# A change to a kernel

A Trainium2 kernel in raw Bass. Each change is traced through the code before it is run; then its result is given, and at the end why.

## The inputs

From the reference program:

~~~python
kernel_name = 'mk_lm_tower_d4_tok_ids256_r4_a9d2ee'
~~~

The reference program's inputs, by name, type and shape:

~~~text
x: int32 [16, 256]
L0_tok_emb: float32 [50257, 64]
L0_tok_W: float32 [64, 64, 9]
L0_tok_b: float32 [64]
L0_attn_Wq: float32 [64, 64]
L0_attn_Wkv: float32 [128, 64]
L0_attn_Wproj: float32 [64, 64]
L0_attn_bproj: float32 [64]
L0_ffn_route_id: int32 [64]
L0_ffn_Wi: float32 [128, 64]
L0_ffn_bi: float32 [128]
L0_ffn_Wr: float32 [2, 16, 128, 128]
L0_ffn_br: float32 [2, 16, 128]
L0_ffn_Ws: float32 [2, 1, 128, 128]
L0_ffn_bs: float32 [2, 1, 128]
L0_ffn_Wo: float32 [64, 128]
L0_ffn_bo: float32 [64]
L1_attn_Wq: float32 [64, 64]
L1_attn_bq: float32 [64]
L1_attn_Wk: float32 [64, 64]
L1_attn_bk: float32 [64]
L1_attn_Wv: float32 [64, 64]
L1_attn_bv: float32 [64]
L1_attn_Wl: float32 [64, 64]
L1_attn_bl: float32 [64]
L1_attn_gamma: float32 [64]
L1_attn_beta: float32 [64]
L1_ffn_gamma: float32 [64]
L1_ffn_beta: float32 [64]
L1_ffn_Wr: float32 [64, 8]
L1_ffn_br: float32 [8]
L1_ffn_W1: float32 [8, 64, 128]
L1_ffn_b1: float32 [8, 128]
L1_ffn_W2: float32 [8, 128, 64]
L1_ffn_b2: float32 [8, 64]
L2_attn_W_Q: float32 [256, 64]
L2_attn_W_K: float32 [64, 64]
L2_attn_W_V: float32 [64, 64]
L2_attn_wq: float32 [4, 64]
L2_attn_wk: float32 [64]
L2_attn_wv: float32 [64]
L2_attn_Wg0: float32 [64, 128]
L2_attn_bg0: float32 [64]
L2_attn_Wg1: float32 [64, 128]
L2_attn_bg1: float32 [64]
L2_attn_Wout: float32 [64, 128]
L2_attn_bout: float32 [64]
L2_ffn_router_w: float32 [8, 64]
L2_ffn_w1: float32 [8, 64, 64]
L2_ffn_b1: float32 [8, 64]
L2_ffn_w2: float32 [8, 64, 64]
L2_ffn_b2: float32 [8, 64]
L3_attn_h0: float32 [64, 64, 1]
L3_attn_numerators: float32 [2, 64, 64, 8]
L3_attn_denumerator: float32 [64, 64, 8]
L3_ffn_attention_mask: float32 [8, 1, 1, 1024]
L3_ffn_wr: float32 [64, 1]
L3_ffn_br: float32 [1]
L3_ffn_w1: float32 [64, 256]
L3_ffn_b1: float32 [256]
L3_ffn_w2: float32 [256, 64]
L3_ffn_b2: float32 [64]
~~~

## The kernel

This version passes the check below. Parts that the changes do not touch are left out, as marked.

~~~python
from contextlib import ExitStack
import concourse.bass as bass
from concourse import mybir
F32 = mybir.dt.float32
BF16 = mybir.dt.bfloat16
I32 = mybir.dt.int32
ALU = mybir.AluOpType
ACT = mybir.ActivationFunctionType
AX = mybir.AxisListType.X
P = 128
B, T, D = 16, 256, 64
CHUNKS = B // 2
U = T // P
G4 = 2 * U
CW = G4 * D
W = 4
# ... lines 17 to 23 left out
def bcast(ap, axis, n):
    ap = ap.unsqueeze(axis)
    shape = list(ap.shape)
    shape[axis] = n
    return ap.broadcast_to(shape)
def chunk_of(H, it, w):
    return H[:, bass.ds(it * (W * CW) + w * CW, CW)]
def groups(ap):
    return ap.rearrange("p (g f) -> p g f", f=D)
# ... lines 33 to 36 left out
def later(it):
    return not (isinstance(it, int) and it == 0)
# ... lines 39 to 42 left out
def staircase(engine, stages, depth, then=None):
    def one_round(it, ahead):
        for n in range(W - 1, W - 1 + depth):
            staircase_step(stages, it, n)
            if ahead and n >= depth:
                staircase_step(stages, it + 1, n - depth)
            if then:
                then(it, ahead, n)
    for n in range(W - 1):
        staircase_step(stages, 0, n)
    with engine.Fori(0, ITERS - 1) as it:
        one_round(it, True)
    one_round(ITERS - 1, False)
def rouse(nc, C, bank, count):
    for _ in range(count):
        nc.tensor.transpose(bank[:, 0:P], C["ident"], C["ident"])
def ladder(stages, spacing, then=None):
    for n in range(spacing * (CHUNKS - 1) + max(k for k, _ in stages) + 1):
        for k, stage in stages:
            if n >= k and (n - k) % spacing == 0 and (n - k) // spacing < CHUNKS:
                stage((n - k) // spacing)
        if then:
            then(n)
class NormBuffers:
    def __init__(self, nc, ctx, prefix):
        def buf(name, shape):
            return ctx.enter_context(nc.sbuf_tensor(f"{prefix}_{name}", shape, F32))
        n = W * G4
        self.st = buf("halves", [P, n, 6])
        self.gap, self.mean, self.var, self.rstd = (buf(x, [P, n]) for x in ("gap", "mean", "var", "rstd"))
        self.xc, self.xn = buf("xc", [P, W, G4, D]), buf("xn", [P, W, G4, D])
class Norm:
    def __init__(self, nc, prefix, buffers):
        self.S = semaphores(nc, prefix, NORM_SEMAPHORES)
        self.st, self.gap, self.mean, self.var, self.rstd, self.xc, self.xn = (
            buffers.st, buffers.gap, buffers.mean, buffers.var, buffers.rstd, buffers.xc, buffers.xn)
        self.prepared, self.centre_only = False, False
        self.gain, self.eps = 1.0, EPS
def norm_stats(nc, v, S, x_of, N, it):
# ... lines 82 to 96 left out
def norm_rstd(nc, pool, S, C, N, it):
    pool.wait_ge(S["norm_var"], it + 1)
    nc.gpsimd.tensor_tensor(N.rstd[:], N.var[:], C.minus_half[:], ALU.pow).then_inc(S["norm_rstd"], 1)
def norm_centre(nc, v, S, x_of, N, xc):
    for w in range(W):
        nc.vector.tensor_tensor(xc[:, w], x_of(w), bcast(N.mean[:, w * G4:(w + 1) * G4], 2, D), ALU.subtract)\
            .then_inc(S["norm_centred"], 1)
def norm_apply(nc, v, S, x_of, N, xc, xn, it):
    norm_centre(nc, v, S, x_of, N, xc)
    for w in range(W):
        v.wait_ge(S["norm_centred"], it * W + w + 1)
        v.wait_ge(S["norm_rstd"], it + 1)
        nc.vector.tensor_tensor(xn[:, w], xc[:, w], bcast(N.rstd[:, w * G4:(w + 1) * G4], 2, D), ALU.mult)\
            .then_inc(S["normed"], 1)
def prepare_next(nc, v, H, C, stats, apply):
    N, x_of = C.next_norm, lambda w: groups(chunk_of(H, 0, w))
    N.prepared = True
    if stats:
        norm_stats(nc, v, N.S, x_of, N, 0)
    if apply and N.centre_only:
        norm_centre(nc, v, N.S, x_of, N, N.xc)
    elif apply:
        norm_apply(nc, v, N.S, x_of, N, N.xc, N.xn, 0)
def prepare_next_rstd(nc, pool, C):
    norm_rstd(nc, pool, C.next_norm.S, C, C.next_norm, 0)
def token_convolution(nc, H, PS, C, dram):
    with ExitStack() as ctx:
        S = semaphores(nc, "tok",
                        "const ids windows_read winT_low winT_high winT_ps0 winT_ps1 winT2_low winT2_high "
                        "tailT yT_ps yT y_ps h_new")
        sb = lambda name, shape, dt=F32: ctx.enter_context(nc.sbuf_tensor(name, shape, dt))
# ... lines 128 to 138 left out
        def _(sp):
# ... lines 140 to 142 left out
            sp.wait_ge(gathered[1], 16 * G4)
            C.load(sp, "early")
            C.load(sp, "gate")
            sp.wait_ge(gathered[5], 16 * G4)
            C.experts.load(sp, (0, 1))
        @block.gpsimd
        def _(pool):
            nc.gpsimd.memset(C.minus_half[:], -0.5).then_inc(S["const"], 1)
            pool.wait_ge(S["ids"], 16)
            for c in range(CHUNKS):
                if c >= slots:
                    pool.wait_ge(S["windows_read"], c - slots + 1)
                for g in range(G4):
                    at = c * G4 + g
                    nc.gpsimd.indirect_dma_start(
                        win[:, c % slots, g, :], None, dram["emb"],
                        bass.IndirectOffsetOnAxis(ap=ids[:, at:at + 1], axis=0)).then_inc(gathered[c], 16)
# ... lines 160 to 162 left out
        def _(pe):
            ident = C["ident"]
            pe.wait_ge(C.sem("base"), C.count("base"))
            def turn_windows(c, r):
                w = c % W
                if r == 0:
                    pe.wait_ge(gathered[c], 16 * G4)
                    if c >= W:
                        pe.wait_ge(S["h_new"], c - W + 1)
# ... lines 172 to 198 left out
            def turn_y(c):
                w = c % W
                pe.wait_ge(S["yT"], c + 1)
                for u in range(U):
                    at = slice(u * P, (u + 1) * P)
                    ins = nc.tensor.transpose(PS[w][:, 0, at], yT[:, w, at], ident)
                ins.then_inc(S["y_ps"], 1)
            ladder([(34, lambda c: turn_windows(c, 0)), (52, lambda c: turn_windows(c, 1)), (71, turn_tails),
                    (82, convolve), (117, turn_y)], 22)
        @block.scalar
        def _(act):
            def copy_windows(c, r):
                w = c % W
                act.wait_ge(S["winT_ps1"] if r else S["winT_ps0"], c + 1)
                nc.scalar.copy(winT[:, w, 2 * r + 1, :], PS[w][:, 1, :]).then_inc(S["winT2_high"] if r else S["winT_high"], 1)
            def copy_tails(c):
                act.wait_ge(S["windows_read"], c + 1)
                nc.scalar.copy(tailT[:, c % W], PS[c % W][:, 0, 0:U * P]).then_inc(S["tailT"], 1)
            def copy_y(c):
                act.wait_ge(S["yT_ps"], c + 1)
                nc.scalar.copy(yT[:, c % W, :], PS[c % W][:, 1, 0:U * P]).then_inc(S["yT"], 1)
            ladder([(39, lambda c: copy_windows(c, 0)), (57, lambda c: copy_windows(c, 1)), (74, copy_tails),
                    (103, copy_y)], 22)
        @block.vector
        def _(v):
# ... lines 224 to 228 left out
            def add_bias(c):
                v.wait_ge(S["y_ps"], c + 1)
                nc.vector.tensor_tensor(groups(H[:, c * CW:(c + 1) * CW]), groups(PS[c % W][:, 0, 0:CW]),
                                        bcast(C["tok_b"], 1, G4), ALU.add).then_inc(S["h_new"], 1)
            def then(n):
                if n == 215:
                    v.wait_ge(S["h_new"], W)
                    prepare_next(nc, v, H, C, True, False)
                if n == 240:
                    prepare_next(nc, v, H, C, False, True)
            ladder([(39, lambda c: copy_windows(c, 0)), (57, lambda c: copy_windows(c, 1)), (119, add_bias)], 22, then)
            v.wait_ge(S["h_new"], CHUNKS)
# ... lines 241 to 392 stand in the diff
SEGS = 2 * T // SEG
RW = 2 * HID + 2
class Experts:
    def __init__(self, nc, ctx, dram):
        self.nc, self.dram = nc, dram
        self.route = ctx.enter_context(nc.sbuf_tensor("rff_route", [1, CHUNKS * SEGS], I32))
        self.routed = ctx.enter_context(nc.sbuf_tensor("rff_routed", [P, CHUNKS, SEGS, RW], F32))
        self.route_loaded = ctx.enter_context(nc.semaphore("rff_route_loaded"))
        self.loaded = [ctx.enter_context(nc.semaphore(f"rff_loaded{c}")) for c in range(CHUNKS)]
        self.shared = ctx.enter_context(nc.sbuf_tensor("rff_shared", [P, 2 * HID], F32))
# ... lines 403 to 407 left out
    def load(self, sp, chunks):
        sp.wait_ge(self.route_loaded, 16)
        for c in chunks:
            for j in range(SEGS):
                at = c * SEGS + j
                e = sp.value_load(self.route[0:1, at:at + 1], min_val=0, max_val=EXPERTS - 1)
                sp.dma_start(self.routed[:, c, j, :], self.dram["routed"][bass.ds(e * P, P), :]).then_inc(self.loaded[c], 16)
    def add_shared(self, engine, add, c):
        engine.wait_ge(self.shared_ready, 1)
        engine.wait_ge(self.loaded[c], 16 * SEGS)
        w = self.routed[:, c, :, 0:2 * HID]
        add(w, w, bcast(self.shared[:], 1, SEGS), ALU.add).then_inc(self.added[c], 1)
    def add_bias(self, nc, C, c):
        nc.gpsimd.tensor_tensor(self.bias[:, c], self.routed[:, c, :, 2 * HID:].rearrange("p j l -> p l j"),
                                bcast(C["rff_bs"], 2, SEGS), ALU.add).then_inc(self.added[c], 1)
def routed_ffn(nc, H, PS, C, dram):
    with ExitStack() as ctx:
        S = semaphores(nc, "rff",
                        "h_new z0_ps z1_ps z0 z1 o_ps xT_ps xT hid_ps h0 h1 h2 oT_ps oT")
        sb = lambda name, shape, dt=F32: ctx.enter_context(nc.sbuf_tensor("rff_" + name, shape, dt))
        N, xc, xn = C.norm, C.norm.xc, C.norm.xn
        S.update(N.S)
        bias = C.experts.bias
        xT = sb("xT", [P, W, U * P])
        hT = [sb(f"hT{l}", [P, W, 2 * T]) for l in range(3)]
        oT = sb("oT", [P, W, T])
        routed = C.experts.routed
        block = ctx.enter_context(nc.Block())
# ... lines 436 to 441 stand in the diff
            pool.wait_ge(C.sem("early"), C.count("early"))
            if not N.prepared:
                norm_rstd(nc, pool, S, C, N, 0)
            for c in range(CHUNKS // 2 + 1, CHUNKS):
                pool.wait_ge(C.experts.loaded[c], 16 * SEGS)
                C.experts.add_bias(nc, C, c)
            C.experts.add_shared(pool, nc.gpsimd.tensor_tensor, CHUNKS // 2 + 1)
            norm_rstd(nc, pool, S, C, N, 1)
            prepare_next_rstd(nc, pool, C)
        @block.vector
        def _(v):
            v.wait_ge(C.sem("early"), C.count("early"))
            for c in range(CHUNKS // 2 + 2, CHUNKS):
                C.experts.add_shared(v, nc.vector.tensor_tensor, c)
            def normalise(it):
                norm_stats(nc, v, S, hx(it), N, it)
                norm_apply(nc, v, S, hx(it), N, xc, xn, it)
            def one_round(it, ahead):
                for l in range(2):
                    for w in range(W):
                        v.wait_ge(C.experts.added[it * W + w], 2)
                        v.wait_ge(S["z0_ps"] if l == 0 else S["z1_ps"], it * W + w + 1)
                        z = hT[l + 1][:, w].rearrange("p (j n) -> p j n", n=SEG)
                        nc.vector.tensor_tensor(z, PS[w][:, l, :].rearrange("p (j n) -> p j n", n=SEG),
                                                bcast(bias[:, it * W + w, l, :], 2, SEG), ALU.add)\
                            .then_inc(S["z0"] if l == 0 else S["z1"], 1)
                    if l == 0 and ahead:
                        normalise(it + 1)
                    elif l == 0:
                        prepare_next(nc, v, H, C, True, True)
                for w in range(W):
                    v.wait_ge(S["o_ps"], it * W + w + 1)
                    x = hx(it)(w)
                    nc.vector.tensor_tensor(x, x, groups(PS[w][:, 1, 0:CW]), ALU.add).then_inc(S["h_new"], 1)
                v.wait_ge(S["h_new"], it * W + W)
            if not N.prepared:
# ... lines 478 to 481 left out
        def _(act):
            act.wait_ge(C.sem("early"), C.count("early"))
            with act.Fori(0, ITERS) as it:
                for w in range(W):
                    act.wait_ge(S["xT_ps"], it * W + w + 1)
                    nc.scalar.copy(xT[:, w], PS[w][:, 0, 0:U * P]).then_inc(S["xT"], 1)
# ... lines 488 to 502 left out
        def _(pe):
            ident = C["ident"]
            first = C["rff_wi"]
            pe.wait_ge(C.sem("early"), C.count("early"))
            for it in range(ITERS):
                for w in range(W):
                    pe.wait_ge(S["normed"], it * W + w + 1)
# ... lines 510 to 512 left out
                    ins.then_inc(S["xT_ps"], 1)
                for w in range(W):
                    pe.wait_ge(S["xT"], it * W + w + 1)
                    if it:
                        pe.wait_ge(S["h_new"], (it - 1) * W + w + 1)
# ... lines 518 to 521 left out
                for l in range(2):
                    for w in range(W):
                        pe.wait_ge(S["h0"] if l == 0 else S["h1"], it * W + w + 1)
                        pe.wait_ge(C.experts.added[it * W + w], 2)
# ... lines 526 to 545 left out
def batchnorm_attention(nc, H, PS, C, dram):
    with ExitStack() as ctx:
        S = semaphores(nc, "bna",
                        "zeros h_plus_x bn_var bn_rstd v_ps v score_ps top bound probT_ps probT_low inv out_ps "
                        "scaled attn FT no_sum lower_sum halves aggregated sum1_ps sum1_moved sum2 sum2_ps spread_ps "
                        "bn_mean bn_gap bn_spread bn_gain centred y_ps h_new xT_ps xT qk_ps qk prob probT_high aT_ps aT attnT_ps y")
        sb = lambda name, shape, dt=F32: ctx.enter_context(nc.sbuf_tensor("bna_" + name, shape, dt))
        N, xc, xn = C.norm, C.norm.xc, C.norm.xn
        S.update(N.S)
        xT = sb("xT", [P, W, U * P])
# ... lines 556 to 559 left out
        inv = sb("inv", [P, W, 4])
        prob = sb("prob", [P, W, 4, T])
        probT = sb("probT", [P, W, 2, 2 * T])
        aT = sb("aT", [P, W, T])
# ... lines 564 to 574 left out
        hx = lambda it: (lambda w: groups(chunk_of(H, it, w)))
# ... lines 576 to 583 left out
        def _(pool):
            nc.gpsimd.memset(q[:], 0.0).then_inc(S["zeros"], 1)
            nc.gpsimd.memset(v[:], 0.0).then_inc(S["zeros"], 1)
            def add_x(it):
                for w in range(W):
                    pool.wait_ge(S["normed"], it * W + w + 1)
                    x = hx(it)(w)
                    nc.gpsimd.tensor_tensor(x, x, xn[:, w], ALU.add).then_inc(S["h_plus_x"], 1)
# ... lines 592 to 601 left out
        def _(vec):
            vec.wait_ge(S["zeros"], 2)
            vec.wait_ge(C.sem("early"), C.count("early"))
            def add_bv(it, w):
                vec.wait_ge(S["v_ps"], it * W + w + 1)
# ... lines 607 to 615 left out
            def bounds(it, w):
                vec.wait_ge(S["top"], it * W + w + 1)
                nc.vector.tensor_scalar(top[:, w], top[:, w], -1.0 / D, None, ALU.mult).then_inc(S["bound"], 1)
            def copy_probT(it, w):
                vec.wait_ge(S["probT_ps"], it * W + w + 1)
                nc.vector.tensor_copy(probT[:, w, 0, :], PS[w][:, 0, :]).then_inc(S["probT_low"], 1)
                nc.vector.reciprocal(inv[:, w], total[:, w]).then_inc(S["inv"], 1)
            def scale_rows(it, w):
                vec.wait_ge(S["inv"], it * W + w + 1)
# ... lines 625 to 642 left out
            stages = [(5, scale_rows), (5, add_bl), (3, copy_probT), (2, row_tops), (2, bounds), (1, add_bv),
                      (6, channel_sums)]
            nc.vector.memset(running[:, 0:1], 0.0).then_inc(S["lower_sum"], 1)
            def then(it, ahead, n):
                if ahead and n == 4:
                    norm_stats(nc, vec, S, hx(it + 1), N, it + 1)
                if ahead and n == 5:
                    vec.wait_ge(S["h_plus_x"], it * W + W)
                    norm_apply(nc, vec, S, hx(it + 1), N, xc, xn, it + 1)
# ... lines 652 to 686 left out
            for c in range(CHUNKS):
                at = slice(c * CW, (c + 1) * CW)
                vec.wait_ge(S["y_ps"], c + 1)
                nc.vector.tensor_tensor(H[:, at], H[:, at], y_banks[c % 3], ALU.add).then_inc(S["h_new"], 1)
                if c + W < CHUNKS:
                    centre_channels(c + W)
                if c == W:
                    vec.wait_ge(S["h_new"], W)
# ... lines 695 to 697 left out
        def _(act):
            act.wait_ge(S["zeros"], 2)
            act.wait_ge(C.sem("early"), C.count("early"))
            def copy_xT(it, w):
                act.wait_ge(S["xT_ps"], it * W + w + 1)
                nc.scalar.copy(xT[:, w], PS[w][:, 0, 0:U * P]).then_inc(S["xT"], 1)
# ... lines 704 to 711 left out
            def exponentials(it, w):
                act.wait_ge(S["bound"], it * W + w + 1)
                for s in range(4):
                    ins = nc.scalar.activation(prob[:, w, s, :], PS[w][:, s // 2, (s % 2) * T:(s % 2 + 1) * T],
                                               ACT.Exp, bias=top[:, w, s:s + 1], scale=1.0 / D,
                                               accum_out=total[:, w, s:s + 1])
                ins.then_inc(S["prob"], 1)
# ... lines 719 to 721 left out
            def copy_aT(it, w):
                act.wait_ge(S["aT_ps"], it * W + w + 1)
                nc.scalar.copy(aT[:, w], PS[w][:, 0, 0:T]).then_inc(S["aT"], 1)
# ... lines 725 to 727 left out
            stages = [(6, copy_FT), (4, copy_aT), (3, copy_probT), (2, exponentials), (1, add_bqk), (0, copy_xT)]
# ... lines 729 to 738 left out
        def _(pe):
            ident = C["ident"]
            pe.wait_ge(C.sem("base"), C.count("base"))
            pe.wait_ge(C.sem("early"), C.count("early"))
            def turn_x(it, w):
                pe.wait_ge(S["normed"], it * W + w + 1)
                if later(it):
                    pe.wait_ge(S["FT"], it * W + (w + 1 - W))
                for u in range(U):
                    ins = nc.tensor.transpose(PS[w][:, 0, u * P:(u + 1) * P],
                                              xn[:, w, 2 * u:2 * u + 2, :].rearrange("p g f -> p (g f)"), ident)
                ins.then_inc(S["xT_ps"], 1)
            def queries_keys_values(it, w):
                pe.wait_ge(S["xT"], it * W + w + 1)
                nc.tensor.matmul(PS[w][:, 0, 0:T], C["bna_wq"], xT[:, w], start=True, stop=True)
                nc.tensor.matmul(PS[w][:, 0, T:2 * T], C["bna_wk"], xT[:, w], start=True, stop=True)\
                    .then_inc(S["qk_ps"], 1)
                for u in range(U):
                    ins = nc.tensor.matmul(PS[w][:, 1, u * P:(u + 1) * P], xT[:, w, u * P:(u + 1) * P], C["bna_wv"],
                                           start=True, stop=True)
                ins.then_inc(S["v_ps"], 1)
# ... lines 760 to 797 left out
            stages = [(6, turn_output), (5, output), (4, weigh_values), (3, turn_prob), (2, scores),
# ... lines 799 to 830 left out
PARTS = 3
# ... lines 832 to 843 left out
        self.nc, self.v, self.S, self.t = nc, v, S, t
# ... lines 845 to 875 left out
        self.stats, self.apply, self.turn, self.copy, self.logits, self.gate, self.parts, self.expand = (
            stats, apply, turn, copy, logits, gate, parts, expand)
# ... lines 878 to 881 left out
def gelu_moe(nc, H, PS, C, dram, pre, hid, again):
# ... lines 883 to 885 left out
    with ExitStack() as ctx:
        S = semaphores(nc, pre,
                       "y_ps h_plus_x h_new gw_read yT b2_split b2 logit_ps exp gate parts parts_zero identb "
                       "gT_ps gT gelu gate_ps gw sel xT_ps xT hid_ps")
        sb = lambda name, shape, dt=F32: ctx.enter_context(nc.sbuf_tensor(f"{pre}_{name}", shape, dt))
        N, xc, xn = C.norm, C.norm.xc, C.norm.xn
        S.update(N.S)
        xT = sb("xT", [P, CHUNKS * T])
# ... lines 894 to 904 left out
        hx = lambda it: (lambda w: groups(chunk_of(H, it, w)))
# ... lines 906 to 934 left out
        def _(v):
# ... lines 936 to 959 left out
            def ahead(it, i):
# ... lines 961 to 974 left out
            def add_output(pair):
                v.wait_ge(S["y_ps"], pair + 1)
                if not again:
                    v.wait_ge(S["h_plus_x"], 2 * pair + 2)
                x = pair_of(H, pair)
                nc.vector.tensor_tensor(x, x, y_bank[pair % 2], ALU.add).then_inc(S["h_new"], 1)
            v.wait_ge(C.sem(pre), C.count(pre))
            split(S["b2_split"], 0, C[pre + "_b2"], [b2b[:, k, :] for k in range(PARTS)], b2r)
            nc.vector.tensor_copy(identb[:], C["ident"]).then_inc(S["identb"], 1)
# ... lines 984 to 1031 left out
        def _(act):
# ... lines 1033 to 1042 left out
            def exponentials(it):
                act.wait_ge(S["gate"], it * GATE_STEPS + 8)
                nc.scalar.activation(t.e[:], t.m2[:], ACT.Exp).then_inc(S["exp"], 1)
# ... lines 1046 to 1074 left out
        def _(pe):
            ident = C["ident"]
            w1 = C[pre + "_w1"].rearrange("p (s n) -> p s n", s=SL)
            w2 = C[pre + "_w2"].rearrange("p (s f) -> p s f", s=SL)
            def turn_x(it, k):
                for w in (2 * k, 2 * k + 1):
                    pe.wait_ge(S["normed"], it * W + w + 1)
                    if it and k:
                        pe.wait_ge(S["xT"], it * 2 + 1)
                    for u in range(U):
                        at = (w % 2 * U + u) * P
                        ins = nc.tensor.transpose((opening_bank if (it, k) == (0, 1) else ahead_bank)[:, at:at + P],
                                                  xn[:, w, 2 * u:2 * u + 2, :].rearrange("p g f -> p (g f)"), ident)
                ins.then_inc(S["xT_ps"], 1)
# ... lines 1089 to 1186 left out
ROPE = 16
# ... lines 1188 to 1190 left out
BLOCKS = T // BLK
# ... lines 1192 to 1195 left out
def window_attention(nc, H, PS, C, dram):
    with ExitStack() as ctx:
        S = semaphores(nc, "win",
                        "zeros kv_ms kv_rms ms rms roped v pv_ps0 pv_ps1 tables masks mixed_ps mixed squares kv_sums square_sums kv_rmsed rmsed "
                        "rope_terms qT_ps qT score_ps top shifted prob probT_ps probT inv O0 O1 "
                        "back_terms0 back_terms1 turned0 turned1 OT_ps OT y_ps biased h_new xT_ps xT kv_ps kv q_ps kT_ps kT")
        sb = lambda name, shape, dt=F32: ctx.enter_context(nc.sbuf_tensor("win_" + name, shape, dt))
        N, xc, xn = C.norm, C.norm.xc, C.norm.xn
        S.update(N.S)
        xT = sb("xT", [P, W, T])
# ... lines 1206 to 1220 left out
        inv = sb("inv", [P, 2, 2, BLOCKS])
# ... lines 1222 to 1246 left out
        def _(pool):
# ... lines 1248 to 1266 left out
            def add_bias(c):
                pool.wait_ge(S["normed"], c + 1)
                pool.wait_ge(S["mixed"], 2)
                x = x_of(c)
                nc.gpsimd.tensor_tensor(x, x, bcast(obias[:], 1, G4), ALU.add).then_inc(S["biased"], 1)
            def values(c):
                pool.wait_ge(S["roped"], c + 1)
                nc.gpsimd.tensor_tensor(v[:, c % W, :, :, 0:D], qkv[:, c % W, QG + 1::2],
                                        C["win_wv"].unsqueeze(1).unsqueeze(1).broadcast_to([P, U, 2, D]), ALU.mult)\
                    .then_inc(S["v"], 1)
# ... lines 1277 to 1285 left out
            def then(n):
                if n == 96:
                    norm_rstd(nc, pool, S, C, N, 1)
                if n == 600:
                    prepare_next_rstd(nc, pool, C)
# ... lines 1291 to 1293 left out
        def _(vec):
# ... lines 1295 to 1304 left out
            nc.vector.tensor_copy(identb[:], C["ident"]).then_inc(S["masks"], 1)
# ... lines 1306 to 1366 left out
            def add_output(c):
                vec.wait_ge(S["y_ps"], 2 * c + 2)
                vec.wait_ge(S["biased"], c + 1)
                x = H[:, c * CW:(c + 1) * CW].rearrange("p (u h f) -> p u h f", u=U, h=2)
                nc.vector.tensor_tensor(x, x, PS[c % W][:, :, 0:U * D].rearrange("p h (u f) -> p u h f", u=U), ALU.add)\
                    .then_inc(S["h_new"], 1)
            def normalise(c):
# ... lines 1374 to 1384 left out
            def then(n):
                if n == 62:
                    norm_stats(nc, vec, S, lambda w: x_of(W + w), N, 1)
                if n == 588:
                    vec.wait_ge(S["h_new"], W)
                    vec.wait_ge(S["xT_ps"], CHUNKS)
                    prepare_next(nc, vec, H, C, True, False)
                if n == 634:
                    prepare_next(nc, vec, H, C, False, True)
                if n in WIN_PIECES:
                    C.denominators.invert(vec, len(M1_PIECES) + WIN_PIECES.index(n))
# ... lines 1396 to 1400 left out
        def _(act):
            act.wait_ge(C.sem("win"), C.count("win"))
            act.wait_ge(S["zeros"], 5)
            def copy_xT(c):
                act.wait_ge(S["xT_ps"], c + 1)
                nc.scalar.copy(xT[:, c % W], PS[c % W][:, 0, 0:T]).then_inc(S["xT"], 1)
# ... lines 1407 to 1429 left out
            def exponentials(c):
                act.wait_ge(S["shifted"], c + 1)
                nc.scalar.activation(prob[:, c % 2, :, WIN:], e[:, c % 2], ACT.Exp, scale=D ** -0.5)\
                    .then_inc(S["prob"], 1)
# ... lines 1434 to 1445 left out
        def _(pe):
            ident = C["ident"]
            wq, wkv = C["win_qkv"][:, 0:HEADS * D], C["win_qkv"][:, HEADS * D:]
            pe.wait_ge(C.sem("win"), C.count("win"))
            def turn_x(c):
                w = c % W
                pe.wait_ge(S["normed"], c + 1)
                if c == 3:
                    pe.wait_ge(S["mixed"], 2)
                if c >= W:
                    pe.wait_ge(S["h_new"], c - W + 1)
                for u in range(U):
                    ins = nc.tensor.transpose(PS[w][:, 0, u * P:(u + 1) * P],
                                              xn[:, w, 2 * u:2 * u + 2, :].rearrange("p g f -> p (g f)"), ident)
                ins.then_inc(S["xT_ps"], 1)
# ... lines 1461 to 1555 left out
            def then(n):
# ... lines 1557 to 1581 left out
STEP = 512
QUAD = 32
STEPS = D * D // STEP
# ... lines 1585 to 1590 left out
class Denominators:
    def __init__(self, nc, ctx, work, dram):
        self.nc, self.dram = nc, dram
        self.ht = ctx.enter_context(nc.sbuf_tensor("rat_ht", [P, 2, D * D], F32, side="right"))
        self.inv = work.enter_context(nc.sbuf_tensor("rat_inv", [P, STEPS, STEP], F32, side="right"))
# ... lines 1596 to 1601 left out
    def load(self, sp):
        sp.dma_start(self.taps[D:P, :], self.dram["rat_taps"][D:P, :]).then_inc(self.loaded, 16)
# ... lines 1604 to 1626 left out
    def invert(self, v, n):
        s, k = n // 4, n % 4
        at = self.inv[:, s, k * P:(k + 1) * P]
        v.wait_ge(self.power, s + 1)
        self.nc.vector.reciprocal(at, at).then_inc(self.inverted, 1)
# ... lines 1632 to 1634 left out
class Numerators:
# ... lines 1636 to 1640 left out
    def load(self, sp):
        sp.dma_start(self.taps[0:D, :], self.dram["rat_taps"][0:D, :]).then_inc(self.loaded, 16)
def rational_convolution(nc, H, PS, C, dram):
    with ExitStack() as ctx:
        S = semaphores(nc, "rat",
                        "zeros coef_ps terms ht xf_ps xf nyq nyq_done hf_ps bias hf_re hf_im ends prod_ps prod_even "
                        "prod_odd prodT_ps x1 Y out_ps h_new")
        sb = lambda name, shape, dt=F32: ctx.enter_context(nc.sbuf_tensor("rat_" + name, shape, dt))
        N, xc, xn = C.norm, C.norm.xc, C.norm.xn
# ... lines 1650 to 1693 left out
        def _(v):
# ... lines 1695 to 1725 left out
            def normalise(c):
                w = c - W
                at = slice(w * G4, (w + 1) * G4)
                v.wait_ge(S["xf_ps"], w + 1)
                nc.vector.tensor_tensor(xc[:, w], x_of(c), bcast(N.mean[:, at], 2, D), ALU.subtract)\
                    .then_inc(S["norm_centred"], 1)
                v.wait_ge(S["norm_centred"], c + 1)
                v.wait_ge(S["norm_rstd"], 2)
                nc.vector.tensor_tensor(xn[:, w], xc[:, w], bcast(N.rstd[:, at], 2, D), ALU.mult)\
                    .then_inc(S["normed"], 1)
# ... lines 1736 to 1814 left out
        def _(pe):
            ident = C["ident"]
# ... lines 1817 to 1830 left out
            def forward(c):
                pe.wait_ge(S["normed"], c + 1)
# ... lines 1833 to 1899 left out
def depth_ffn(nc, H, PS, C, dram):
    with ExitStack() as ctx:
        S = semaphores(nc, "dep",
                        "stored h_plus_x wb own wn compared rank taken scale y_ps ys h_new xT_ps xT wb_ps hid0_ps "
                        "hid1_ps hid0 hid1 yT_ps yT")
        sb = lambda name, shape, dt=F32: ctx.enter_context(nc.sbuf_tensor("dep_" + name, shape, dt))
        N, xc, xn = C.norm, C.norm.xc, C.norm.xn
        S.update(N.S)
        xT = sb("xT", [P, W, T])
# ... lines 1909 to 1918 left out
        hx = lambda it: (lambda w: groups(chunk_of(H, it, w)))
        @block.sync
        def _(sp):
            ov = C.out.rearrange("(h c) (u p) f -> u h p c f", h=2, u=U)
            hv = H[:].rearrange("p (c u h f) -> p u h c f", c=CHUNKS, u=U, h=2)
            for r in range(ITERS):
                sp.wait_ge(S["h_new"], (r + 1) * W)
# ... lines 1926 to 1931 left out
        def _(pool):
            def add_x(it):
                for w in range(W):
                    pool.wait_ge(S["normed"], it * W + w + 1)
                    x = hx(it)(w)
                    nc.gpsimd.tensor_tensor(x, x, xn[:, w], ALU.add).then_inc(S["h_plus_x"], 1)
# ... lines 1938 to 1943 left out
        def _(v):
            v.wait_ge(C.sem("dep"), C.count("dep"))
            before = C["dep_before"].rearrange("p (u n) -> p u n", u=U)
            def one_round(it, ahead):
# ... lines 1948 to 1951 left out
                    nc.vector.tensor_tensor(own[:, w], wb[:, w], bcast(C["ident"], 1, 2 * U), ALU.mult)\
# ... lines 1953 to 1977 left out
                if ahead:
                    v.wait_ge(S["h_plus_x"], it * W + W)
                    v.wait_ge(S["xT_ps"], it * W + W)
                    norm_apply(nc, v, S, hx(it + 1), N, xc, xn, it + 1)
                v.wait_ge(S["scale"], it + 1)
                for w in range(W):
# ... lines 1984 to 1986 left out
                    nc.vector.tensor_tensor(g4(ys[:, w]), g4(groups(PS[w][:, 1, 0:CW])), s, ALU.mult).then_inc(S["ys"], 1)
                for w in range(W):
# ... lines 1989 to 1991 left out
                    nc.vector.tensor_tensor(x, x, ys[:, w], ALU.add).then_inc(S["h_new"], 1)
                v.wait_ge(S["h_new"], it * W + W)
# ... lines 1994 to 1999 left out
        def _(act):
            act.wait_ge(C.sem("dep"), C.count("dep"))
            with act.Fori(0, ITERS) as it:
                for w in range(W):
                    act.wait_ge(S["xT_ps"], it * W + w + 1)
                    nc.scalar.copy(xT[:, w], PS[w][:, 0, 0:T]).then_inc(S["xT"], 1)
# ... lines 2006 to 2019 left out
        def _(pe):
            ident = C["ident"]
# ... lines 2022 to 2026 left out
            def one_round(it, first):
                for w in range(W):
                    pe.wait_ge(S["normed"], it * W + w + 1)
# ... lines 2030 to 2032 left out
                    ins.then_inc(S["xT_ps"], 1)
                for w in range(W):
                    pe.wait_ge(S["xT"], it * W + w + 1)
# ... lines 2036 to 2058 left out
                for w in range(W):
                    pe.wait_ge(C.sem("base"), C.count("base"))
                    pe.wait_ge(S["yT"], it * W + w + 1)
                    for u in range(U):
                        at = slice(u * P, (u + 1) * P)
                        ins = nc.tensor.transpose(PS[w][:, 1, at], yT[:, w, at], ident)
# ... lines 2065 to 2068 left out
def lay_out(np, x):
    f32 = np.float32
    x = {k: np.asarray(v) for k, v in x.items()}
    def both(w):
        z = np.zeros((2, D, 2, w.shape[1]), w.dtype)
        z[0, :, 0], z[1, :, 1] = w, w
        return z.reshape(2 * D, 2 * w.shape[1])
    def each(w):
        z = np.zeros((2, D, 2, w.shape[1]), w.dtype)
        z[0, :, 0], z[1, :, 1] = w, w
        return z.reshape(2 * D, 2 * w.shape[1])
    def column(b):
        return np.concatenate([b] * (P // b.shape[0]))[:, None]
    def rows(b):
        return np.repeat(b.reshape(1, -1), P, axis=0)
    groups_ = {}
    c = groups_["base"] = {}
    c["ident"] = np.eye(P, dtype=f32)
    taps = x["L0_tok_W"].transpose(2, 1, 0).reshape(KS * D, D)
    main = taps[:KC * P].reshape(KC, P, D).transpose(1, 0, 2).reshape(P, KC * D)
    c["tok_w"] = np.concatenate([main, both(taps[KC * P:])], axis=1)
    c["tok_b"] = rows(x["L0_tok_b"])
    c = groups_["early"] = {}
# ... lines 2092 to 2098 stand in the diff
    c["rff_bs"] = x["L0_ffn_bs"][:, 0].T
    c["rff_bi"], c["rff_bo"] = column(x["L0_ffn_bi"]), column(x["L0_ffn_bo"])
    for k in "qkvl":
        c["bna_w" + k] = both(x["L1_attn_W" + k])
    eye = np.eye(D, dtype=f32)
    lower, upper = np.kron([[1], [0]], np.tile(eye, 2)), np.kron([[0], [1]], np.tile(eye, 2))
    c["bna_halves"] = np.concatenate([lower + upper, upper, lower - upper], axis=1).astype(f32)
    c["bna_bv"], c["bna_bl"] = rows(x["L1_attn_bv"]), rows(x["L1_attn_bl"])
    c["bna_gamma"], c["bna_beta"] = column(x["L1_attn_gamma"]), column(x["L1_attn_beta"])
    c["bna_bq"], c["bna_bk"] = column(x["L1_attn_bq"]), column(x["L1_attn_bk"])
    c = groups_["gate"] = {}
    c["prio"] = rows(np.arange(E8, 0, -1, dtype=f32))
    def lanes(a):
        pad = np.zeros((D - PW, a.shape[1]), f32)
        return np.concatenate([np.tile(a, (PARTS, 1)), pad] * 2)
    c["gmask"] = lanes(np.kron(np.eye(U, dtype=f32), np.ones((E8, 1), f32)))
# ... lines 2115 to 2118 left out
    ):
# ... lines 2120 to 2128 left out
        pick = np.kron(np.eye(E8, dtype=f32), np.ones((1, hid), f32))
# ... lines 2130 to 2132 left out
    qkv = np.concatenate([x["L2_attn_W_Q"], x["L2_attn_W_K"], x["L2_attn_W_V"]])
# ... lines 2134 to 2147 left out
    ones = np.ones((ROPE,), f32)
# ... lines 2149 to 2188 left out
    den = np.concatenate([np.ones((D, D, 1), f32), x["L3_attn_denumerator"]], axis=2)
    num = np.concatenate([np.zeros((D, D, 1), f32), x["L3_attn_numerators"][0]], axis=2)
# ... lines 2191 to 2233 left out
class Packed:
    def __init__(self, nc, ctx, layout, dram):
# ... lines 2236 to 2242 left out
        for group, (width, _) in layout.items():
            if group not in SLOT:
                self.tensors[group] = ctx.enter_context(nc.sbuf_tensor(f"w_{group}", [P, width], F32))[:]
            self.sems[group] = ctx.enter_context(nc.semaphore(f"loaded_{group}"))
    def load(self, sp, group):
        sp.dma_start(self.tensors[group], self.dram["w_" + group]).then_inc(self.sems[group], 16)
# ... lines 2249 to 2258 left out
def tower(nc, dram, layout, out):
    with ExitStack() as ctx:
        H = ctx.enter_context(nc.sbuf_tensor("H", [P, CHUNKS * CW], F32))
        PS = [ctx.enter_context(nc.psum_tensor(f"PS{w}", [P, 2, 512], F32)) for w in range(W)]
        C = Packed(nc, ctx, layout, dram)
        minus_half = ctx.enter_context(nc.sbuf_tensor("minus_half", [P, W * G4], F32))
        C.minus_half = minus_half
        C.out = out
        stages = [
# ... lines 2268 to 2320 left out
~~~

## The check

Each version is built for the chip and then run in the instruction-level simulator with its race detector on. The run must end, and the outputs must be finite and agree with the reference within bounds. A version can fail by a data race, a semaphore race, a deadlock, NaN or inf, wrong values, a read of memory that it has not written, or a refusal by the build. The simulator fills memory that was never written with NaN and refuses most reads of bytes that still belong to an earlier tile. The race detector takes semaphore waits and drains, with what follows from them, as order. Queue order serves between TensorE's matmuls and transposes, except in the row-tile case below; on another engine it does not order a compute instruction's write after an earlier compute instruction's read, whatever the distance. It also counts as data races, when nothing orders them, two engines on one PSUM bank and 32-partition quadrant, reads included; two matmuls from different row tiles of one tiling mode into one bank and quadrant; and two Pool instructions in which different Q7 cores both read or both write the same 16 partitions, the cores being counted from each operand's start partition. A wait on an engine's compute instruction covers its earlier compute instructions. Most reads of SBUF or PSUM bytes last written under another tensor's name are refused, padding included.

## Change 1, to the kernel above

~~~diff
--- before.py
+++ after.py
@@ -241,152 +241,184 @@
 def linear_attention(nc, H, PS, C, dram):
     with ExitStack() as ctx:
         S = semaphores(nc, "lin",
-                        "ones qk_ps neg expneg qk ctx_ps cm attn_ps den inv aT proj_ps proj h_new xT_ps xT v_ps "
+                        "ones qk_ps neg expneg qk ctx_ps cm attn_ps den inv a aT_ps aT proj_ps proj h_new xT_ps xT v_ps "
                         "v1")
         sb = lambda name, shape, dt=F32: ctx.enter_context(nc.sbuf_tensor("lin_" + name, shape, dt))
         N, xc, xn = C.norm, C.norm.xc, C.norm.xn
         S.update(N.S)
+        PARTS_OF = P // 8
+        WIDE = P + PARTS_OF
         xT = sb("xT", [P, W, U, P])
         neg = sb("neg", [P, W, 2, U * P])
         qk = sb("qk", [P, W, 2, U * P])
-        v1 = sb("v1", [P, W, U, 2, P])
-        cm = sb("cm", [P, W, 2, P])
-        num = sb("num", [P, W, U * P])
-        inv = sb("inv", [P, W, U * P])
+        v1 = sb("v1", [P, W, U, WIDE])
+        cm = sb("cm", [P, W, WIDE])
+        den = sb("den", [P, W, U, PARTS_OF])
+        inv = sb("inv", [P, W, U, PARTS_OF])
+        a = sb("a", [P, W, U, P])
         aT = sb("aT", [P, W, U, P])
+        proj = sb("proj", [P, W, U * P])
         block = ctx.enter_context(nc.Block())
         hx = lambda it: (lambda w: groups(chunk_of(H, it, w)))
+        attended = lambda w: PS[w][:, 0, 0:U * WIDE].rearrange("p (u n) -> p u n", u=U)
         @block.sync
         def _(sp):
-            C.experts.load(sp, (2, 3, 4, 5, 6, 7))
+            C.experts.load(sp, (2, 3, 4, 5, 6))
         @block.gpsimd
         def _(pool):
-            nc.gpsimd.memset(v1[:, :, :, 1, :], 1.0).then_inc(S["ones"], 1)
+            nc.gpsimd.memset(v1[:, :, :, P:WIDE], 1.0).then_inc(S["ones"], 1)
             if not N.prepared:
                 norm_rstd(nc, pool, S, C, N, 0)
+            norm_rstd(nc, pool, S, C, N, 1)
             pool.wait_ge(C.sem("early"), C.count("early"))
-            for c in range(CHUNKS // 2):
-                C.experts.add_shared(pool, nc.gpsimd.tensor_tensor, c)
-                C.experts.add_bias(nc, C, c)
-            norm_rstd(nc, pool, S, C, N, 1)
-            for c in range(CHUNKS // 2, CHUNKS // 2 + 1):
+            for c in range(CHUNKS // 2 + 1):
                 C.experts.add_shared(pool, nc.gpsimd.tensor_tensor, c)
                 C.experts.add_bias(nc, C, c)
             prepare_next_rstd(nc, pool, C)
         @block.vector
         def _(v):
+            def normalise(c):
+                w = c - W
+                v.wait_ge(S["norm_centred"], c + 1)
+                v.wait_ge(S["norm_rstd"], 2)
+                v.wait_ge(S["xT_ps"], w + 1)
+                nc.vector.tensor_tensor(xn[:, w], xc[:, w], bcast(N.rstd[:, w * G4:(w + 1) * G4], 2, D), ALU.mult)\
+                    .then_inc(S["normed"], 1)
+            def negative_parts(c):
+                w = c % W
+                v.wait_ge(S["qk_ps"], c + 1)
+                nc.vector.tensor_scalar(neg[:, w], PS[w][:, 0, :].rearrange("p (a n) -> p a n", a=2),
+                                        0.0, None, ALU.min).then_inc(S["neg"], 1)
+            def elu(c):
+                w = c % W
+                v.wait_ge(S["expneg"], c + 1)
+                nc.vector.scalar_tensor_tensor(qk[:, w].rearrange("p a n -> p (a n)"), PS[w][:, 0, :], 0.0,
+                                               neg[:, w].rearrange("p a n -> p (a n)"), ALU.max, ALU.add)\
+                    .then_inc(S["qk"], 1)
+            def mask_context(c):
+                w = c % W
+                v.wait_ge(S["ctx_ps"], c + 1)
+                nc.vector.tensor_tensor(cm[:, w], PS[w][:, 1, 0:WIDE], C["lin_mask"], ALU.mult).then_inc(S["cm"], 1)
+            def divide(c):
+                w = c % W
+                v.wait_ge(S["attn_ps"], c + 1)
+                nc.vector.tensor_scalar(den[:, w], attended(w)[:, :, P:], 1e-6, None, ALU.max).then_inc(S["den"], 1)
+                v.wait_ge(S["den"], c + 1)
+                nc.vector.reciprocal(inv[:, w], den[:, w]).then_inc(S["inv"], 1)
+                v.wait_ge(S["inv"], c + 1)
+                nc.vector.tensor_tensor(a[:, w].rearrange("p u (h d) -> p u h d", d=8),
+                                        attended(w)[:, :, 0:P].rearrange("p u (h d) -> p u h d", d=8),
+                                        bcast(inv[:, w], 3, 8), ALU.mult).then_inc(S["a"], 1)
+            def add_output(c):
+                w = c % W
+                v.wait_ge(S["proj_ps"], c + 1)
+                nc.vector.tensor_tensor(groups(proj[:, w]), groups(PS[w][:, 1, 0:CW]), bcast(C["lin_b"], 1, G4), ALU.add)\
+                    .then_inc(S["proj"], 1)
+                v.wait_ge(S["proj"], c + 1)
+                x = groups(H[:, c * CW:(c + 1) * CW])
+                nc.vector.tensor_tensor(x, x, groups(proj[:, w]), ALU.add).then_inc(S["h_new"], 1)
+            def then(n):
+                if n == 164:
+                    v.wait_ge(S["h_new"], W)
+                    prepare_next(nc, v, H, C, True, False)
+                if n == 252:
+                    prepare_next(nc, v, H, C, False, True)
+                if n % 28 == 22 and n < W * 28:
+                    normalise(W + n // 28)
+            if not N.prepared:
+                norm_stats(nc, v, S, hx(0), N, 0)
+                norm_apply(nc, v, S, hx(0), N, xc, xn, 0)
+            norm_stats(nc, v, S, hx(1), N, 1)
+            norm_centre(nc, v, S, hx(1), N, xc)
             v.wait_ge(S["ones"], 1)
             v.wait_ge(C.sem("early"), C.count("early"))
             nc.vector.tensor_tensor(C.experts.shared[:].rearrange("p (l n) -> p l n", l=2),
                                     C["rff_shared"].rearrange("p (l n) -> p l n", l=2),
                                     bcast(C["ident"], 1, 2), ALU.add).then_inc(C.experts.shared_ready, 1)
-            def negative_parts(it, w):
-                v.wait_ge(S["qk_ps"], it * W + w + 1)
-                nc.vector.tensor_scalar(neg[:, w], PS[w][:, 0, :].rearrange("p (a n) -> p a n", a=2),
-                                        0.0, None, ALU.min).then_inc(S["neg"], 1)
-            def elu(it, w):
-                v.wait_ge(S["expneg"], it * W + w + 1)
-                nc.vector.scalar_tensor_tensor(qk[:, w].rearrange("p a n -> p (a n)"), PS[w][:, 0, :], 0.0,
-                                               neg[:, w].rearrange("p a n -> p (a n)"), ALU.max, ALU.add)\
-                    .then_inc(S["qk"], 1)
-            def mask_context(it, w):
-                v.wait_ge(S["ctx_ps"], it * W + w + 1)
-                nc.vector.tensor_tensor(cm[:, w], PS[w][:, 1, 0:2 * P].rearrange("p (a n) -> p a n", a=2),
-                                        bcast(C["lin_mask"], 1, 2), ALU.mult).then_inc(S["cm"], 1)
-            def bound(it, w):
-                v.wait_ge(S["attn_ps"], it * W + w + 1)
-                nc.vector.tensor_scalar(num[:, w], PS[w][:, 0, U * P:2 * U * P], 1e-6, None, ALU.max)\
-                    .then_inc(S["den"], 1)
-            def invert(it, w):
-                v.wait_ge(S["den"], it * W + w + 1)
-                nc.vector.reciprocal(inv[:, w], num[:, w]).then_inc(S["inv"], 1)
-            def divide(it, w):
-                v.wait_ge(S["inv"], it * W + w + 1)
-                nc.vector.tensor_tensor(aT[:, w].rearrange("p u q -> p (u q)"), PS[w][:, 0, 0:U * P], inv[:, w],
-                                        ALU.mult).then_inc(S["aT"], 1)
-            def add_bias(it, w):
-                v.wait_ge(S["proj_ps"], it * W + w + 1)
-                nc.vector.tensor_tensor(groups(num[:, w]), groups(PS[w][:, 1, 0:CW]), bcast(C["lin_b"], 1, G4), ALU.add)\
-                    .then_inc(S["proj"], 1)
-            def add_output(it, w):
-                v.wait_ge(S["proj"], it * W + w + 1)
-                x = hx(it)(w)
-                nc.vector.tensor_tensor(x, x, groups(num[:, w]), ALU.add).then_inc(S["h_new"], 1)
-            stages = [(5, add_bias), (5, add_output), (4, bound), (4, invert), (4, divide), (3, mask_context),
-                      (2, elu), (1, negative_parts)]
-            def then(it, ahead, n):
-                if not ahead and n in (4, 5):
-                    prepare_next(nc, v, H, C, n == 4, n == 5)
-                if ahead and n == 4:
-                    norm_stats(nc, v, S, hx(it + 1), N, it + 1)
-                if ahead and n == 5:
-                    norm_apply(nc, v, S, hx(it + 1), N, xc, xn, it + 1)
-                if n == 6 + W - 2:
-                    v.wait_ge(S["h_new"], it * W + W)
-            if not N.prepared:
-                norm_stats(nc, v, S, hx(0), N, 0)
-                norm_apply(nc, v, S, hx(0), N, xc, xn, 0)
-            staircase(v, stages, 6, then)
+            ladder([(16, negative_parts), (26, elu), (34, mask_context), (50, divide), (64, add_output)], 28, then)
+            v.wait_ge(S["h_new"], CHUNKS)
         @block.scalar
         def _(act):
-            def copy_xT(it, w):
-                act.wait_ge(S["xT_ps"], it * W + w + 1)
+            def copy_xT(c):
+                w = c % W
+                act.wait_ge(S["xT_ps"], c + 1)
                 nc.scalar.copy(xT[:, w].rearrange("p u q -> p (u q)"), PS[w][:, 0, 0:U * P]).then_inc(S["xT"], 1)
-            def exponentials(it, w):
-                act.wait_ge(S["neg"], it * W + w + 1)
+            def copy_v(c):
+                w = c % W
+                act.wait_ge(S["v_ps"], c + 1)
+                nc.scalar.copy(v1[:, w, :, 0:P], PS[w][:, 1, 0:U * P].rearrange("p (u n) -> p u n", u=U))\
+                    .then_inc(S["v1"], 1)
+            def exponentials(c):
+                w = c % W
+                act.wait_ge(S["neg"], c + 1)
                 nc.scalar.activation(neg[:, w], neg[:, w], ACT.Exp).then_inc(S["expneg"], 1)
-                act.wait_ge(S["v_ps"], it * W + w + 1)
-                nc.scalar.copy(v1[:, w, :, 0, :], PS[w][:, 1, 0:U * P].rearrange("p (u n) -> p u n", u=U))\
-                    .then_inc(S["v1"], 1)
-            stages = [(1, exponentials), (0, copy_xT)]
-            staircase(act, stages, 6)
+            def copy_aT(c):
+                w = c % W
+                act.wait_ge(S["aT_ps"], c + 1)
+                nc.scalar.copy(aT[:, w].rearrange("p u q -> p (u q)"), PS[w][:, 1, 0:U * P]).then_inc(S["aT"], 1)
+            ladder([(3, copy_xT), (19, copy_v), (21, exponentials), (57, copy_aT)], 28)
         @block.tensor
         def _(pe):
             ident = C["ident"]
             pe.wait_ge(C.sem("base"), C.count("base"))
             pe.wait_ge(C.sem("early"), C.count("early"))
-            def turn_x(it, w):
-                pe.wait_ge(S["normed"], it * W + w + 1)
-                if later(it):
-                    pe.wait_ge(S["h_new"], it * W + (w + 1 - W))
+            def turn_x(c):
+                w = c % W
+                pe.wait_ge(S["normed"], c + 1)
+                if c >= W:
+                    pe.wait_ge(S["a"], c - W + 1)
                 for u in range(U):
                     ins = nc.tensor.transpose(PS[w][:, 0, u * P:(u + 1) * P],
                                               xn[:, w, 2 * u:2 * u + 2, :].rearrange("p g f -> p (g f)"), ident)
                 ins.then_inc(S["xT_ps"], 1)
-            def queries_keys_values(it, w):
-                pe.wait_ge(S["xT"], it * W + w + 1)
+            def queries_keys(c):
+                w = c % W
+                pe.wait_ge(S["xT"], c + 1)
                 nc.tensor.matmul(PS[w][:, 0, 0:U * P], C["lin_q"], xT[:, w].rearrange("p u q -> p (u q)"),
                                  start=True, stop=True)
                 for u in range(U):
                     ins = nc.tensor.matmul(PS[w][:, 0, (U + u) * P:(U + u + 1) * P], xT[:, w, u, :], C["lin_k"],
                                            start=True, stop=True)
                 ins.then_inc(S["qk_ps"], 1)
+            def values(c):
+                w = c % W
+                if c >= W:
+                    pe.wait_ge(S["proj"], c - W + 1)
                 for u in range(U):
                     ins = nc.tensor.matmul(PS[w][:, 1, u * P:(u + 1) * P], xT[:, w, u, :], C["lin_v"],
                                            start=True, stop=True)
                 ins.then_inc(S["v_ps"], 1)
-            def context(it, w):
-                pe.wait_ge(S["v1"], it * W + w + 1)
-                pe.wait_ge(S["qk"], it * W + w + 1)
+            def context(c):
+                w = c % W
+                pe.wait_ge(S["v1"], c + 1)
+                pe.wait_ge(S["qk"], c + 1)
+                pe.wait_ge(S["ones"], 1)
                 for u in range(U):
-                    ins = nc.tensor.matmul(PS[w][:, 1, 0:2 * P], qk[:, w, 1, u * P:(u + 1) * P],
-                                           v1[:, w, u].rearrange("p a n -> p (a n)"), start=(u == 0),
-                                           stop=(u == U - 1))
+                    ins = nc.tensor.matmul(PS[w][:, 1, 0:WIDE], qk[:, w, 1, u * P:(u + 1) * P], v1[:, w, u],
+                                           start=(u == 0), stop=(u == U - 1))
                 ins.then_inc(S["ctx_ps"], 1)
-            def attention(it, w):
-                pe.wait_ge(S["cm"], it * W + w + 1)
-                for a in range(2):
-                    ins = nc.tensor.matmul(PS[w][:, 0, a * U * P:(a + 1) * U * P], cm[:, w, a, :], qk[:, w, 0, :],
-                                           start=True, stop=True)
+            def attention(c):
+                w = c % W
+                pe.wait_ge(S["cm"], c + 1)
+                for u in range(U):
+                    ins = nc.tensor.matmul(attended(w)[:, u], qk[:, w, 0, u * P:(u + 1) * P], cm[:, w], start=True,
+                                           stop=True)
                 ins.then_inc(S["attn_ps"], 1)
-            def project(it, w):
-                pe.wait_ge(S["aT"], it * W + w + 1)
+            def turn_attended(c):
+                w = c % W
+                pe.wait_ge(S["a"], c + 1)
+                for u in range(U):
+                    ins = nc.tensor.transpose(PS[w][:, 1, u * P:(u + 1) * P], a[:, w, u, :], ident)
+                ins.then_inc(S["aT_ps"], 1)
+            def project(c):
+                w = c % W
+                pe.wait_ge(S["aT"], c + 1)
                 for u in range(U):
                     ins = nc.tensor.matmul(PS[w][:, 1, u * P:(u + 1) * P], aT[:, w, u, :], C["lin_o"],
                                            start=True, stop=True)
                 ins.then_inc(S["proj_ps"], 1)
-            stages = [(5, project), (4, attention), (3, context), (1, queries_keys_values), (0, turn_x)]
-            staircase(pe, stages, 6)
+            ladder([(55, turn_attended), (0, turn_x), (30, context), (61, project), (8, queries_keys), (15, values),
+                    (46, attention)], 28)
 HID = 128
 EXPERTS = 16
 SEG = 64
@@ -436,6 +468,7 @@
         hx = lambda it: (lambda w: groups(chunk_of(H, it, w)))
         @block.sync
         def _(sp):
+            C.experts.load(sp, (7,))
             C.load(sp, "m1")
         @block.gpsimd
         def _(pool):
@@ -2092,7 +2125,8 @@
     wq, wk, wv = x["L0_attn_Wq"].T, x["L0_attn_Wkv"][:D].T, x["L0_attn_Wkv"][D:].T
     c["lin_q"], c["lin_k"], c["lin_v"], c["lin_o"] = both(wq), both(wk), both(wv), both(x["L0_attn_Wproj"].T)
     c["lin_b"] = rows(x["L0_attn_bproj"])
-    c["lin_mask"] = np.kron(np.eye(P // 8, dtype=f32), np.ones((8, 8), f32))
+    of_part = np.eye(P // 8, dtype=f32)
+    c["lin_mask"] = np.concatenate([np.kron(of_part, np.ones((8, 8), f32)), np.kron(of_part, np.ones((8, 1), f32))], axis=1)
     c["rff_wi"] = np.tile(x["L0_ffn_Wi"].T, (2, 1))
     c["rff_shared"] = x["L0_ffn_Ws"][:, 0].transpose(2, 0, 1).reshape(P, 2 * P)
     c["rff_wo"] = x["L0_ffn_Wo"].T
~~~

### Trace

1. The hunks in order.
 - Semaphores: adds `a` and `aT_ps`; `aT` now belongs to ScalarE.
 - Buffers: PARTS_OF = 16, WIDE = 144. `v1` is [128,4,2,144], `cm` [128,4,144], `den` and `inv` [128,4,2,16]; `a` and `proj` are new, `num` is gone. `attended(w)` is PS[w] bank 0, columns 0:288.
 - Sync: expert load 7 moves from this block to the routed block.
 - Pool: memset of columns 128:144, `norm_rstd(1)` moved early, then experts 0..4.
 - Vector: stats and centring for chunks 4..7 up front, `normalise`, and a ladder with spacing 28 for neg, elu, mask, divide and add.
 - Scalar: ladder of four copies/exps.
 - Tensor: ladder of seven stages; `turn_x` waits on `a`, `values` on `proj`.
 - `lay_out`: `lin_mask` becomes 128 x 144.

2. Shapes and algebra. `context` gives [k feature, 144]: 128 value columns and 16 columns of sum(k). The mask is kron(I16, ones(8,8)) = 128x128 beside kron(I16, ones(8,1)) = 128x16. `attention` uses q [feature, token] as stationary and `cm` as moving, giving [token, 144]: numerators, then one denominator per 8-wide part. `bcast(inv[:, w], 3, 8)` is [128,2,16,8], matching `a` as `(h d)` with d=8. `turn_attended` returns it to [feature, token], which `project` needs. The max with 1e-6 precedes the reciprocal as before. The values agree.

3. Operand legality. 288 fp32 = 1152 bytes, inside a 2 KiB bank. Each VectorE op has at most one PSUM tensor input (`attended` or PS, with SBUF `inv`, mask, `neg` or bias). `a` has three free dims; tensor_tensor takes three 3-D patterns, and in `divide` partition plus three free dims is the same form as the window stage's `add_output` on [P,u,h,f]. The memset is on SBUF. All fp32. Space: the old block took 4+8+8+8+4+4+4+4 = 44 KiB, the new one 4+8+8+4.5+2.25+0.5+0.5+4+4+4 = 39.75 KiB; "early" grows by 64 bytes. No total can be formed for that, and the growth is small.

4. Deadlock. Steps n for chunk c, all +28c: turn_x 0, copy_xT 3, queries_keys 8, values 15, negative_parts 16, copy_v 19, exponentials 21, elu 26, context 30, mask 34, attention 46, divide 50, turn_attended 55, copy_aT 57, project 61, add_output 64. Every wait of one stage on another points to a smaller n. Does reuse break this? turn_x(4) at n=112 needs normed 5 (normalise(4) at n=22) and a 1 (n=50). values(4) at 127 needs proj 1 (64). turn_x(7) at 196 needs normalise(7) at 106. n=164 waits h_new 4, issued at 148. The last n is 7*28+64 = 260, so the hook at 252 runs. No cycle among the ladders.

5. Pool against Vector. Pool does the memset, then waits norm_var 2, which `norm_stats(..., 1)` gives before Vector waits `ones`. Pool then waits shared_ready, which Vector gives before its ladder. `prepare_next_rstd` waits the next norm_var, given at n=164; Vector needs that rstd at n=252. Loads 2..4 come from Sync independently. No cycle.

6. Early overwrite of rstd, mean and xc. Could `norm_rstd(1)` overwrite `rstd` while `norm_apply(0)` reads it? Its wait on norm_var 2 is met by a Vector instruction after those reads, and such a wait covers earlier ones. `norm_centre(1)` writes `xc` shortly after: the reader, `norm_apply(0)`, sits in the token block via `prepare_next(..., False, True)` at n=240, which sets `prepared`. The block boundary separates them; buffers of the token block are freed and reused across engines there. In the unprepared branch only unseen waits in `norm_stats` could order it, but the printed token block prepares `C.next_norm`. `norm_stats` followed at once by `norm_centre` is the routed block's `normalise`, so the mean's read after write has the same adjacency; the body is left out.

7. xn. normalise(4+w) writes `xn[:, w]` after `xT_ps >= w+1`, the end of turn_x(w)'s read, and reads `xc` after norm_centred c+1 and rstd after norm_rstd 2. The next norm's apply at n=252 follows add_output(6) at 232, whose proj_ps 7 is at PE step 229, past turn_x(7) at 196. That covers PE's reads of xn and, through normed 8, Vector's reads of xc. The n=164 stats rewrite mean and var after norm_centred 8 and norm_rstd 2 were waited by n=106.

8. Bank 0 of PS[w]. turn_x, copy_xT (wait xT_ps), queries_keys (wait xT), negative_parts and elu, then attention: its wait cm c+1 comes from mask(c), later than elu(c) on Vector. divide reads it; turn_x(c+4) waits a >= c+1. Closed.

9. Bank 1. values, copy_v, context (waits v1), mask, turn_attended (waits a, issued after mask), copy_aT, project (waits aT), add_output, then values(c+4) with `pe.wait_ge(S["proj"], c - W + 1)`. No two engines are ever unordered there. Each two-matmul accumulation of context is issued consecutively, so no other first flag clears its bits.

10. SBUF reuse by c+4.
 - `xT`: copy_xT(4) waits turn_x(4), PE step 112, after values(0) at 15.
 - `neg`: negative_parts(4) waits qk_ps 5 at step 120; context(0) at 30 had waited elu's `qk`.
 - `qk`: elu(4) is behind the same qk_ps 5, past attention(0) at 46.
 - `v1`: v_ps 5 at 127 is after context(0); the ones columns are never rewritten, and context waits `ones`.
 - `cm`: ctx_ps 5 at 142 is past 46.
 - `den`: its reader was waited through inv.
 - `inv`, `a`: attn_ps 5 at 158 is past turn_attended(0) at 55, which had waited a 1.
 - `aT`: aT_ps 5 at 167 is past project(0) at 61.

11. `proj` is the delicate one. add_output(4) rewrites proj[0], last read by Vector's own add into H, which signals only h_new. PE no longer waits h_new anywhere. Does anything order the write? add_output(4) runs at n = 64+112 = 176, and the hook at n=164 runs `v.wait_ge(S["h_new"], W)`. That covers the readers of proj[0..3], and add_output(7) touches only proj[3]. Closed by that line.

12. H. add_output(c) for c>=4 writes H after normalise(c) waited norm_centred c+1, covering the earlier stats and centre reads. For c<4 those reads were in the token block. The stats at n=164 read chunks 0..3 after h_new 4; add_output(4..7) touch other chunks.

13. Expert 7. The routed block's Sync waits route_loaded and posts SEGS = 8 DMAs; Pool and Vector there wait `loaded[7]` at 16*8 = 128. Pool's linear loop covers 0..4, the routed block's Pool and Vector together 5..7, so `added` reaches 2 for each. Nothing in the linear block reads chunk 7.

14. Weighing. No fault was found. The riskiest access is the rewrite of `proj` in add_output(4), closed by the h_new wait at n=164; next is `norm_centre(1)` over `xc`, resting on the block boundary and the prepared path. The forecast is that the version passes.

Verdict before the run: it passes the check (chance of passing: 88 in 100).

### Result

The version passed the check. It also gave the right result on a Trainium2 chip.

## Why change 1 passed

A near version failed with a data race:

~~~text
RaceCondition: Single-core race (core 0)
READ(norm_rstd) without proper synchronization with prior op WRITE(norm_rstd) which is Pool instruction #52, but this READ is only synchronized with Pool instructions through #41.
Prior Instruction I-1593 :  PL TensorTensor wait:S[norm2_norm_var]>=1 out=[dt.float32@norm_rstd_set:[[16, 128], [1, 16]]] in=[dt.float32@norm_var_set:[[16, 128], [1, 16]], dt.float32@minus_half_set:[[16, 128], [1, 16]]] op=AluOpType.pow  update:S[norm2_norm_rstd]++1
[cut]
~~~

From that version to this one:

~~~diff
--- before.py
+++ after.py
@@ -324,6 +324,6 @@
                 if n == 252:
                     prepare_next(nc, v, H, C, False, True)
-                if n % 28 == 20 and W * 28 - 8 <= n < CHUNKS * 28 - 8:
-                    normalise((n + 8) // 28)
+                if n % 28 == 22 and n < W * 28:
+                    normalise(W + n // 28)
             if not N.prepared:
                 norm_stats(nc, v, S, hx(0), N, 0)
~~~

The fragile place is the shared `norm_rstd` buffer. At n = 164 `prepare_next(nc, v, H, C, True, False)` gives the next norm's var. Pool's `prepare_next_rstd(nc, pool, C)` waits only for that var, then overwrites rstd, which `normalise` still has to read for this norm.

Here `if n % 28 == 22 and n < W * 28:` fires at n = 22, 50, 78 and 106 and runs `normalise(W + n // 28)` for chunks 4 to 7. All four reads stand before the stats at 164 on Vector. Pool's wait on `norm2_norm_var` is met by a later Vector instruction, and by the check's rule a wait covers that engine's earlier ones, so reads precede the write.

The near version ran `normalise((n + 8) // 28)` at n = 104, 132, 160 and 188. Chunk 7, at 188, came after the stats. Its `v.wait_ge(S["norm_rstd"], 2)` counts this norm's own semaphore, so it does not order the read with instruction I-1593, which updates `norm2_norm_rstd`. The message says so: the read is synchronized through Pool #41, the write is #52. Its printed part names no reader; chunk 7's is the only read of rstd that the ladder issues after the stats without a wait on `norm2_norm_rstd`.

The deciding rule comes from the check and the message.

The trace in hindsight. The forecast was right. Step 7 came nearest: "n=164 stats rewrite mean and var after norm_centred 8 and norm_rstd 2 were waited by n=106" places all four `normalise` calls before the stats. Step 5 named `prepare_next_rstd` only when looking for a deadlock; no step checked its rewrite of rstd against the reads in `normalise`, the order that the near version broke. Step 6 used the same covering rule, but for `norm_rstd(1)` only. Recounted: normalise 22, 50, 78, 106; add_output(3) at 148; project(6) at 229; last n 260; 44 against 39.75 KiB. Step 6 rested partly on the left-out body of `norm_stats`, and step 3 formed no space total; the pass settles both for this build. The `proj` doubt of step 11 closes by its quoted line.

To carry over. When a ladder prepares the next norm into buffers shared with the current one, check that every read of the current rstd is issued, on the stats' engine, before the stats whose semaphore releases the other engine's overwrite, or that the overwriting engine otherwise waits for that read, since the reader's wait on the current norm's own `norm_rstd` does not protect it.
